# A change to a kernel

A Trainium2 kernel in raw Bass. Each change is traced through the code before it is run; then its result is given, and at the end why.

## The inputs

The reference program's inputs, by name, type and shape:

~~~text
x: float32 [2, 512, 128]
ctx_1024: float32 [2, 32, 128]
mask_BxS2_bk1: bool [2, 32]
mask_BxS2_bk0: bool [2, 32]
L0_xattn_Wq: float32 [128, 128]
L0_xattn_Wk: float32 [128, 128]
L0_xattn_Wv: float32 [128, 128]
L0_xattn_Wo: float32 [128, 128]
L0_ffn_gate_w: float32 [128, 8]
L0_ffn_sh_gate: float32 [128, 256]
L0_ffn_sh_up: float32 [128, 256]
L0_ffn_sh_down: float32 [256, 128]
L0_ffn_rt_gate: float32 [8, 128, 256]
L0_ffn_rt_up: float32 [8, 128, 256]
L0_ffn_rt_down: float32 [8, 256, 128]
L1_xattn_rms_scale: float32 [128]
L1_xattn_q_w: float32 [4, 128, 32]
L1_xattn_kv_w: float32 [2, 1, 128, 32]
L1_xattn_out_w: float32 [4, 32, 128]
L1_ffn_gate_w: float32 [128, 8]
L1_ffn_w1: float32 [8, 128, 512]
L1_ffn_b1: float32 [8, 512]
L1_ffn_w2: float32 [8, 512, 128]
L1_ffn_b2: float32 [8, 128]
~~~

## The kernel

This version passes the check below. Parts that the changes do not touch are left out, as marked.

~~~python
from contextlib import ExitStack
import numpy as np
import concourse.bass as bass
from concourse import mybir
ALU = mybir.AluOpType
ACT = mybir.ActivationFunctionType
F32 = mybir.dt.float32
F32R = mybir.dt.float32r
BF16 = mybir.dt.bfloat16
U8 = mybir.dt.uint8
U32 = mybir.dt.uint32
AX_X = mybir.AxisListType.X
P = 128
B, S, D = 2, 512, 128
T = S // P
SC = 32
H0, H1 = 16, 4
HD0, HD1 = D // H0, D // H1
E = 8
# ... lines 20 to 23 left out
U0 = E + 1
# ... lines 25 to 32 left out
ATT0 = dict(stats=0, normed=1, turned=2, scores01=2, sub01=3, scores23=3, sub23=4, sums=5, probs01=6, probs23=7,
            out=8, add=9, normed2=10, turned2=11, logits=11, route=12, _n=13)
ATT1 = dict(y=0, add_y=1, normed=2, turned=3, queries=3, rotate=4, scores=4, softmax=5, sums=6, probs=6, out=7,
            add=8, normed2=9, turned2=10, logits=10, route=11, weights=12, bias=13, _n=15)
BESIDE = {(0, 0): (0, 1), (0, 1): (2, 1), (1, 0): (2, 2)}
PA_ = dict(ctxT=0, wkT=64, wvT=192, wq=320, woT=448, bm0=576, bm0s=592, ident=608, _end=736)
PB_ = dict(qw=0, kw=128, vw=160, ow=192, rms=320, gate0=321, gate1=329, b1=337, bm1=369, bm1s=373,
           cosk=377, sink=409, iota=441, _end=449)
def two_moe_layers(nc, x, pack_a, pack_b, selectors, b2_rows, rope_q, ctx, masks, w0, w1, out):
    with ExitStack() as stack:
        def sb(name, shape, dt=F32):
            return stack.enter_context(nc.sbuf_tensor(name, shape, dt))
        def sem(name):
            return stack.enter_context(nc.semaphore(name))
        bank = [stack.enter_context(nc.psum_tensor(f"bank{i}", [P, 512], F32)) for i in range(8)]
        def tiles(ap):
            return ap.rearrange("p (t d) -> p t d", t=T)
        X = sb("X", [P, B, T, D])
# ... lines 51 to 57 left out
        ones1 = sb("ones1", [1, P], BF16)
# ... lines 59 to 62 left out
        VW0 = sb("VW0", [P, B, 4, D])
        zT = sb("zT", [P, S])
        Sc = sb("Sc", [P, T, H0, SC])
        PT = KVbd[:].rearrange("p k b h s -> p (k b h s)").rearrange("p (t c q) -> p t c q", t=T, c=4)
        mx0 = sb("mx0", [P, T, H0])
        sm0 = sb("sm0", [P, T, H0])
        rs0 = sb("rs0", [P, T, H0])
# ... lines 70 to 73 left out
        mn = sb("mn", [B * SC, D])
        mnT = sb("mnT", [P, B * SC])
# ... lines 76 to 84 left out
        VW1 = sb("VW1", [P, B, D])
        qr = sb("qr", [P, 2, S])
# ... lines 87 to 91 left out
        st = sb("st", [P, T, 6])
        mv = sb("mv", [P, T, 2])
        ve = sb("ve", [P, T])
# ... lines 95 to 101 stand in the diff
        top = sb("top", [P, T, 8])
        ix = sb("ix", [P, T, 8], U32)
# ... lines 104 to 112 left out
        cT16 = sb("cT16", [2 * E, B, S], F32R)
        selr = sb("selr", [2 * E, E, P], F32R)
        b2hi = sb("b2hi", [2 * E, D], F32R)
        b2lo = sb("b2lo", [2 * E, D], F32R)
        b2c = sb("b2c", [P, S])
# ... lines 118 to 128 left out
        hlo = sb("hlo", [P, HR, S], F32R)
        yT = sb("yT", [P, S])
# ... lines 131 to 133 left out
        acc = sb("acc", [P, S])
        ident = pa[:, PA_["ident"]:PA_["ident"] + P]
        def a_(name, n):
            return pa[:, PA_[name]:PA_[name] + n]
        def b_(name, n):
            return pb[:, PB_[name]:PB_[name] + n]
        def over_rows(ap, n):
            return ap.unsqueeze(1).to_broadcast([ap.shape[0], n, ap.shape[1]])
        def over_cols(ap, n):
            return ap.unsqueeze(2).to_broadcast([ap.shape[0], ap.shape[1], n])
        names = """pa_in pb_in sel_in b2_in rope_in ctx_in mask_in out_stored
            const_set maskb_set kv0_psum kbd0_set m0_psum m0_set vbd0_set vw0_psum vw0_set
            csq_set cve_set crs_set mn_set mnT_psum mnT_set rms1_set wts1_set kv1_psum kr_parts kr_set kvbd1_set
# ... lines 147 to 153 stand in the diff
            down0_done up_psum gelu_hi_set gelu_set hi1_set lo1_set down1_done cb_psum cbs_set ym_set acc_set
            accT_psum""".split()
        s = {n: sem(n) for n in names}
        x_in = [sem(f"x_in{g}") for g in range(B)]
        w_in = [sem(f"w_in{i}") for i in range(RAW)]
# ... lines 159 to 167 stand in the diff
            return 2 * C0 * ((n // E) * U0 + n % E + 2)
        def w1_free(e):
            units = min(U0, -(-(e + 1) * W1C // W0C))
# ... lines 171 to 176 stand in the diff
            if slot >= first and (slot - first) % every == 0:
                next(side, None)
        x_d = x.rearrange("b (p t) d -> b p (t d)", t=T)
        out_d = out.rearrange("b (p t) d -> b p (t d)", t=T)
# ... lines 181 to 189 stand in the diff
                    sp.dma_start(raw[:, w % RAW, 0:W0C], w0[w]).then_inc(w_in[w % RAW], 16)
                else:
                    sp.dma_start(raw[:, w % RAW, :], w1[w - U0]).then_inc(w_in[w % RAW], 16)
            for g in range(B):
                sp.wait_ge(s["x_updated"], x_count("o", g))
                sp.dma_start(out_d[g], X[:, g].rearrange("p t d -> p (t d)")).then_inc(s["out_stored"], 16)
            sp.wait_ge(s["out_stored"], 16 * B)
        @block.gpsimd
        def _(pool):
            nc.gpsimd.memset(neg_half[:], -0.5)
            nc.gpsimd.memset(ones1[:], 1.0).then_inc(s["const_set"], 1)
            pool.wait_ge(s["const_set"], 1)
            def power(stage, g):
                pool.wait_ge(s["ve_set"], ln_count(stage, g))
# ... lines 204 to 207 left out
            def weights_low(w):
                r = w % RAW
                if w < U0:
                    hi, lo, c = w0hi[:, w], w0lo[:, w], W0C
                    pool.wait_ge(s["w0hi_set"], w + 1)
                else:
                    hi, lo, c = w1hi[:, w - U0], w1lo[:, w - U0], W1C
                    pool.wait_ge(s["w1hi_set"], w - U0 + 1)
                pool.wait_ge(w_in[r], 16 * (w // RAW + 1))
                nc.gpsimd.tensor_tensor(lo, raw[:, r, 0:c], hi.bitcast(F32), ALU.subtract).then_inc(s["w_lo_set"], 1)
            def normalise0(g, t):
                pool.wait_ge(s["rs0_set"], g * T + t + 1)
                nc.gpsimd.tensor_tensor(Sc[:, t], Sc[:, t],
                                        over_cols(rs0[:, t], SC), ALU.mult).then_inc(s["p_norm"], 1)
            def attention0(g):
                for k in range(ATT0["_n"]):
                    if k == ATT0["stats"]:
                        power("a", g)
                    if k == ATT0["sums"]:
                        for t in range(T):
                            normalise0(g, t)
# ... lines 229 to 234 stand in the diff
            def attention1(g):
                for k in range(ATT1["_n"]):
                    if k == ATT1["add_y"]:
                        power("b", g)
                    if k == ATT1["rotate"]:
                        pool.wait_ge(s["q_sin"], g + 1)
                        nc.gpsimd.tensor_tensor(qr[:, 0], qr[:, 0], qr[:, 1], ALU.add).then_inc(s["q_set"], 1)
# ... lines 242 to 244 left out
                    if k == ATT1["add"]:
                        power("B", g)
                    yield
            def mask_x(n):
# ... lines 249 to 251 left out
                pool.wait_ge(s["ohs_set"], g + 1)
                if n >= 2:
                    pool.wait_ge(s["xmT_psum"], n - 1)
                nc.gpsimd.tensor_tensor(xm[:, n % 2], ZF[:, g], over_cols(ohs[:, g, :, e], D),
                                        ALU.mult).then_inc(s["xm_set"], 1)
            def add_y(n):
# ... lines 258 to 264 left out
                    pool.wait_ge(s["acc_set"], n)
                nc.gpsimd.tensor_tensor(acc[:], ym[:, n % 2], b2c[:] if e == 0 else acc[:],
# ... lines 267 to 275 stand in the diff
                    for c in range(C0):
                        tick(side, 0, g, u * C0 + c)
# ... lines 278 to 280 left out
                        if c == 1 and g == 0 and u + 3 < U0:
                            weights_low(u + 3)
                        if g == 1 and u * C0 + c in W1_AT0:
                            weights_low(U0 + W1_AT0[u * C0 + c])
            for g in range(B):
                side = attention1(1) if g == 0 else None
                for e in range(E):
                    for c in range(C1):
# ... lines 289 to 291 left out
                        if g == 0 and e * C1 + c in W1_AT1:
                            weights_low(U0 + W1_AT1[e * C1 + c])
            add_y(B * E - 1)
        @block.scalar
        def _(act):
            act.dma_start(pa[:], pack_a).then_inc(s["pa_in"], 16)
# ... lines 298 to 303 left out
            def copy(out_, in_):
                return nc.scalar.activation(out_, in_, ACT.Copy)
            def attention0(g):
                for k in range(ATT0["_n"]):
                    if k == ATT0["turned"]:
# ... lines 309 to 311 left out
                        copy(zT[:], bank[6][:]).then_inc(s["zaT_set"], 1)
                    if k == ATT0["sub23"]:
# ... lines 314 to 332 stand in the diff
                    if k == ATT0["route"]:
                        act.wait_ge(s["top_set"], T * r_count(0, g))
                        nc.scalar.activation(th[:], top[:, :, 0], ACT.Tanh, scale=0.5).then_inc(s["th_set"], 1)
                    if k == 1 and g == 1:
                        act.wait_ge(s["vw1_psum"], 1)
                        copy(VW1[:], bank[6][:, 0:B * D].rearrange("p (b d) -> p b d", b=B)).then_inc(s["vw1_set"], 1)
                    yield
            def attention1(g):
                for k in range(ATT1["_n"]):
                    if k == ATT1["y"]:
# ... lines 343 to 345 left out
                        copy(yT[:], bank[4][:]).then_inc(s["yT_set"], 1)
                    if k == ATT1["turned"]:
# ... lines 348 to 352 left out
                        copy(zT[:], bank[7][:]).then_inc(s["zaT_set"], 1)
# ... lines 354 to 362 left out
                    if k == ATT1["turned2"]:
                        act.wait_ge(s["zfT_psum"], r_count(1, g))
                        act.wait_ge(s["gu_psum"], 2 * (g * N0 + C0))
                        copy(zhi[:, g], bank[7][:]).then_inc(s["zhi_set"], 1)
                    if k == ATT1["route"]:
                        act.wait_ge(s["df_set"], g + 1)
                        nc.scalar.activation(th[:], df[:], ACT.Tanh, scale=0.5).then_inc(s["th_set"], 1)
                    if k == ATT1["weights"] + 1:
                        act.wait_ge(s["cT_psum"], g + 1)
                        copy(cT16[:, g], bank[7][0:2 * E, :]).then_inc(s["cT_set"], 1)
                    if k == ATT1["bias"] + 1:
# ... lines 374 to 376 left out
                        copy(b2c[:], bank[6][:]).then_inc(s["b2c_set"], 1)
                    yield
            def masked_high(n):
# ... lines 380 to 382 left out
                copy(xmhi[:, n % 2], bank[5][:]).then_inc(s["xmhi_set"], 1)
            def hidden_high(i):
# ... lines 385 to 387 left out
                copy(hhi[:, i % HR], h[:, i % HB]).then_inc(s["hhi_set"], 1)
            def weights1_high(e):
                w = U0 + e
                act.wait_ge(w_in[w % RAW], 16 * (w // RAW + 1))
                act.wait_ge(s["down0_done"], w1_free(e))
                copy(w1hi[:, e], raw[:, w % RAW, :]).then_inc(s["w1hi_set"], 1)
# ... lines 394 to 404 stand in the diff
                copy(b2hi[:], b2[:]).then_inc(s["b2hi_set"], 1)
            folded_keys(0)
            for _ in attention0(0):
                pass
            for g in range(B):
                side = attention1(0) if g else attention0(1)
                for u in range(U0):
                    for c in range(C0):
                        i = g * N0 + u * C0 + c
                        tick(side, 0, g, u * C0 + c)
                        act.wait_ge(s["gu_psum"], 2 * i + 1)
# ... lines 416 to 422 stand in the diff
                        if g == 1 and u * C0 + c in W1_AT0:
                            weights1_high(W1_AT0[u * C0 + c])
            hidden_high(B * N0 - 1)
            nc.scalar.preload_act_table(ACT.Gelu)
            for g in range(B):
                side = attention1(1) if g == 0 else None
                for e in range(E):
                    for c in range(C1):
# ... lines 431 to 446 left out
                        if c == 2:
# ... lines 448 to 451 left out
                            copy(cbs[:, n % 2], bank[5][:]).then_inc(s["cbs_set"], 1)
                        if g == 0 and e * C1 + c in W1_AT1:
                            weights1_high(W1_AT1[e * C1 + c])
# ... lines 455 to 463 stand in the diff
                    v.bn_aggr(mv[:, t], st[:, t]).then_inc(s["aggr_set"], 1)
                dve.wait_ge(s["aggr_set"], n * T)
                if stage == "b":
                    v.tensor_scalar(ve[:], mv[:, :, 1], 1.0 + RMS_EPS, RMS_EPS * LN_EPS, ALU.mult,
                                    ALU.add).then_inc(s["ve_set"], 1)
                else:
                    v.tensor_scalar(ve[:], mv[:, :, 1], LN_EPS, None, ALU.add).then_inc(s["ve_set"], 1)
            def normalise(stage, g, out_):
                dve.wait_ge(s["rstd_set"], ln_count(stage, g))
                for t in range(T):
                    last = v.tensor_scalar(out_[:, t], X[:, g, t], mv[:, t, 0:1], rstd[:, t:t + 1],
                                           ALU.subtract, ALU.mult)
                last.then_inc(s["za_set" if stage in "ab" else "zf_set"], 1)
            def setup0():
                dve.wait_ge(s["mask_in"], 16)
                for k, fill in enumerate((MASKED0, MASKED1)):
                    last = v.tensor_scalar(maskb[:, k], mask_u8[:, k], -1.0, fill, ALU.add, ALU.mult)
                last.then_inc(s["maskb_set"], 1)
                dve.wait_ge(s["kv0_psum"], 1)
                blocks_of_keys(0)
            def blocks_of_keys(b):
                v.tensor_tensor(Kbd[:, b], over_rows(bank[7][:, b * SC:(b + 1) * SC], H0),
                                over_cols(a_("bm0s", H0), SC), ALU.mult).then_inc(s["kbd0_set"], 1)
            def setup0_rest():
                blocks_of_keys(1)
                for b in range(B):
                    last = v.tensor_tensor(Vbd[:, b], over_rows(bank[7][:, (B + b) * SC:(B + b + 1) * SC], H0),
                                           over_cols(a_("bm0", H0), SC), ALU.mult)
                last.then_inc(s["vbd0_set"], 1)
            def setup1_weights():
                dve.wait_ge(s["ctx_in"], 16)
                v.tensor_tensor(csq[:], ctx_sb[:], ctx_sb[:], ALU.mult).then_inc(s["csq_set"], 1)
                dve.wait_ge(s["csq_set"], 1)
                v.reduce_sum(cms[:], csq[:], AX_X).then_inc(s["csq_set"], 1)
# ... lines 498 to 503 stand in the diff
                half = HD1 // 2
                v.tensor_scalar(wq1[:], q4, rms1[:], None, ALU.mult)
                v.tensor_scalar(wq1s[:, :, 0:half], q4[:, :, half:HD1], rms1[:], None, ALU.mult)
                v.tensor_scalar(wq1s[:, :, half:HD1], q4[:, :, 0:half], rms1[:], None, ALU.mult)
                kw = b_("kw", HD1)
                v.tensor_scalar(wk1[:], over_rows(kw, H1), rms1[:], None, ALU.mult)
                v.tensor_scalar(wk1s[:, :, 0:half], over_rows(kw[:, half:HD1], H1), rms1[:], None, ALU.mult)
                v.tensor_scalar(wk1s[:, :, half:HD1], over_rows(kw[:, 0:half], H1), rms1[:], None, ALU.mult)
                v.tensor_scalar(wv1[:], over_rows(b_("vw", HD1), H1), rms1[:], None,
                                ALU.mult).then_inc(s["wts1_set"], 1)
            def setup1_keys():
                dve.wait_ge(s["kv1_psum"], 1)
                kv = bank[2][:, 0:3 * B * SC].rearrange("p (k b s) -> p k b s", k=3, b=B)
                v.tensor_tensor(kr[:, 0], kv[:, 0], over_rows(b_("cosk", SC), B), ALU.mult)
                v.tensor_tensor(kr[:, 1], kv[:, 1], over_rows(b_("sink", SC), B), ALU.mult).then_inc(s["kr_parts"], 1)
                dve.wait_ge(s["kr_parts"], 1)
                v.tensor_tensor(kr[:, 2], kr[:, 0], kr[:, 1], ALU.add).then_inc(s["kr_set"], 1)
                for b in range(B):
                    v.tensor_tensor(Vbd1[:, b], over_rows(kv[:, 2, b], H1), over_cols(b_("bm1", H1), SC), ALU.mult)
                dve.wait_ge(s["kr_set"], 1)
                for b in range(B):
                    last = v.tensor_tensor(Kbd1[:, b], over_rows(kr[:, 2, b], H1), over_cols(b_("bm1s", H1), SC),
# ... lines 526 to 542 stand in the diff
                dve.wait_ge(s["lg_psum"], n)
                v.tensor_copy(lg[:], bank[6][:, 0:T * E].rearrange("p (t e) -> p t e", t=T)).then_inc(s["lg_set"], 1)
                dve.wait_ge(s["lg_set"], n)
                for t in range(T):
                    v.max(top[:, t], lg[:, t]).then_inc(s["top_set"], 1)
                for t in range(T):
                    dve.wait_ge(s["top_set"], (n - 1) * T + t + 1)
                    last = v.max_index(ix[:, t], top[:, t], lg[:, t])
                last.then_inc(s["ix_set"], 1)
                if layer:
                    v.tensor_tensor(df[:], top[:, :, 0], top[:, :, 1], ALU.subtract).then_inc(s["df_set"], 1)
                dve.wait_ge(s["ix_set"], n)
                v.tensor_copy(ixf[:], ix[:, :, 0:2]).then_inc(s["ixf_set"], 1)
                dve.wait_ge(s["ixf_set"], n)
                v.tensor_tensor(oh[:], over_rows(b_("iota", E), T), over_cols(ixf[:, :, 0], E),
                                ALU.is_equal).then_inc(s["oh_set"], 1)
# ... lines 559 to 570 stand in the diff
                        dve.wait_ge(x_in[g], 16)
                        statistics("a", g)
                        if g == 0:
                            setup0()
                    if k == ATT0["normed"]:
                        if g:
                            dve.wait_ge(s["zaT_psum"], g)
# ... lines 578 to 611 stand in the diff
                        route(0, g)
                        dve.wait_ge(s["th_set"], r_count(0, g))
                        v.tensor_scalar(sc[:, :, 0], th[:], 0.5, 0.5, ALU.mult, ALU.add).then_inc(s["sc_set"], 1)
# ... lines 615 to 622 stand in the diff
                    if k == ATT1["add_y"]:
                        dve.wait_ge(s["yT_psum"], g + 1)
                        add_x(g, bank[6][:])
                        dve.wait_ge(s["x_updated"], x_count("f", g))
                        statistics("b", g)
# ... lines 628 to 638 left out
                    if k == ATT1["softmax"]:
                        dve.wait_ge(s["l1_psum"], g + 1)
                        logits = bank[6][:].rearrange("p (n s) -> p n s", s=SC)
                        v.reduce_max(mx1[:], logits, AX_X).then_inc(s["mx1_set"], 1)
# ... lines 643 to 645 left out
                        v.tensor_tensor(S1[:], logits, over_cols(mx1[:], SC), ALU.subtract).then_inc(s["s1_sub"], 1)
                    if k == ATT1["sums"]:
                        dve.wait_ge(s["s1_exp"], g + 1)
                        v.reduce_sum(sm1[:], S1[:], AX_X).then_inc(s["sm1_set"], 1)
                        dve.wait_ge(s["sm1_set"], g + 1)
                        v.reciprocal(rs1[:], sm1[:]).then_inc(s["rs1_set"], 1)
# ... lines 652 to 686 left out
            def masked_low(n):
# ... lines 688 to 690 left out
                v.tensor_tensor(xmlo[:, n % 2], bank[5][:], xmhi[:, n % 2].bitcast(F32),
                                ALU.subtract).then_inc(s["xmlo_set"], 1)
            def hidden_low(i):
# ... lines 694 to 696 left out
                v.tensor_tensor(hlo[:, i % HR], h[:, i % HB], hhi[:, i % HR].bitcast(F32),
                                ALU.subtract).then_inc(s["hlo_set"], 1)
            for _ in attention0(0):
                pass
            dve.wait_ge(s["b2hi_set"], 1)
            v.tensor_tensor(b2lo[:], b2[:], b2hi[:].bitcast(F32),
                            ALU.subtract).then_inc(s["b2lo_set"], 1)
            for g in range(B):
                side = attention1(0) if g else attention0(1)
                for u in range(U0):
                    for c in range(C0):
                        i = g * N0 + u * C0 + c
                        tick(side, 0, g, u * C0 + c)
                        if c == 0 and g == 0 and u + 3 < U0:
# ... lines 711 to 713 left out
                        if i >= HB:
                            dve.wait_ge(s["hhi_set"], i - HB + 1)
# ... lines 716 to 722 stand in the diff
            hidden_low(B * N0 - 1)
            def weigh_y(n):
# ... lines 725 to 729 left out
            for g in range(B):
                side = attention1(1) if g == 0 else None
                for e in range(E):
                    for c in range(C1):
# ... lines 734 to 745 left out
                        v.tensor_tensor(hlo[:, j % HR], h[:, j % HB], hhi[:, j % HR].bitcast(F32),
                                        ALU.subtract).then_inc(s["lo1_set"], 1)
# ... lines 748 to 754 left out
        def _(pe):
            mm, tr = nc.tensor.matmul, nc.tensor.transpose
            def product(out_, hi, lo, xhi, xlo, start, stop):
                mm(out_, hi, xhi, start=start, stop=False)
                mm(out_, hi, xlo, start=False, stop=False)
                return mm(out_, lo, xhi, start=False, stop=stop)
            def transpose_tiles(dst, src):
                for t in range(T):
# ... lines 763 to 792 stand in the diff
                    if k == 0 and g == 1:
                        pe.wait_ge(s["kvbd1_set"], 1)
                        pe.wait_ge(s["lg_set"], 1)
                        for b in range(B):
                            last = mm(bank[6][:, b * D:(b + 1) * D], Vbd1[:, b].rearrange("p h s -> p (h s)"),
                                      b_("ow", D), start=True, stop=True)
                        last.then_inc(s["vw1_psum"], 1)
                    if k == ATT0["normed"]:
# ... lines 801 to 803 left out
                        transpose_tiles(bank[6], ZA).then_inc(s["zaT_psum"], 1)
                    if k == ATT0["scores01"]:
# ... lines 806 to 812 stand in the diff
                        scores0(g, 1)
                    if k == ATT0["scores23"]:
# ... lines 815 to 819 left out
                    if k == ATT0["probs01"]:
                        transpose_probs0(g, 0)
# ... lines 822 to 836 stand in the diff
                        pe.wait_ge(s["zf_set"], r_count(0, g))
                        transpose_tiles(bank[7], ZF[:, g]).then_inc(s["zfT_psum"], 1)
                    if k == ATT0["logits"]:
                        logits(0, g)
                    yield
            def setup0_keys():
                pe.wait_ge(s["pa_in"], 16)
                mm(bank[7][:, 0:B * SC], a_("wkT", D), a_("ctxT", B * SC), start=True, stop=True)
                mm(bank[7][:, B * SC:2 * B * SC], a_("wvT", D), a_("ctxT", B * SC), start=True,
                   stop=True).then_inc(s["kv0_psum"], 1)
                fold_keys(0)
            def fold_keys(b):
                pe.wait_ge(s["kbd0_set"], b + 1)
                mm(bank[b][:], a_("wq", D), Kbd[:, b].rearrange("p h s -> p (h s)"), start=True,
                   stop=True).then_inc(s["m0_psum"], 1)
            def fold_values():
                pe.wait_ge(s["vbd0_set"], 1)
                for b in range(B):
                    for c in range(4):
                        last = mm(bank[2 + b][:, c * D:(c + 1) * D],
                                  Vbd[:, b, 4 * c:4 * c + 4].rearrange("p h s -> p (h s)"), a_("woT", D),
                                  start=True, stop=True)
# ... lines 859 to 865 stand in the diff
                    last = mm(bank[2][:, k * B * SC:(k + 1) * B * SC], w[:].rearrange("p h d -> p (h d)"), mnT[:],
                              start=True, stop=True)
                last.then_inc(s["kv1_psum"], 1)
            def attention1(g):
                for k in range(ATT1["_n"]):
                    if k == ATT1["y"]:
# ... lines 872 to 874 left out
                        else:
                            pe.wait_ge(s["lg_set"], B)
                        for t in range(T):
                            last = tr(bank[6][:, t * P:(t + 1) * P], yT[:, t * P:(t + 1) * P], ident)
                        last.then_inc(s["yT_psum"], 1)
# ... lines 880 to 882 left out
                    if k == ATT1["queries"]:
                        pe.wait_ge(s["zaT_set"], B + g + 1)
                        pe.wait_ge(s["x_updated"], x_count("f", g))
                        mm(bank[6][:], wq1[:].rearrange("p h d -> p (h d)"), zT[:], start=True,
# ... lines 887 to 889 left out
                    if k == ATT1["scores"]:
                        pe.wait_ge(s["q_set"], g + 1)
                        for t in range(T):
# ... lines 893 to 895 left out
                            last = mm(o, ones1[:], over_rows(maskb[:, 1, g * SC:(g + 1) * SC], H1), start=False,
                                      stop=True)
                        last.then_inc(s["l1_psum"], 1)
                    if k == ATT1["probs"]:
                        pe.wait_ge(s["p1_norm"], g + 1)
                        for t in range(T):
                            last = tr(bank[7][:, t * P:(t + 1) * P],
                                      S1[:, t * H1:(t + 1) * H1].rearrange("p h s -> p (h s)"), ident)
                        last.then_inc(s["p1T_psum"], 1)
                    if k == ATT1["out"]:
                        pe.wait_ge(s["p1T_set"], g + 1)
                        for t in range(T):
                            last = mm(bank[6][:, t * D:(t + 1) * D], P1T[:, t], VW1[:, g], start=True, stop=True)
                        last.then_inc(s["o1_psum"], 1)
                    if k == ATT1["normed2"]:
                        pe.wait_ge(s["zf_set"], r_count(1, g))
                        transpose_tiles(bank[7], ZF[:, g]).then_inc(s["zfT_psum"], 1)
                    if k == ATT1["logits"]:
                        logits(1, g)
                    if k == ATT1["weights"]:
                        pe.wait_ge(s["c16_set"], g + 1)
                        pe.wait_ge(s["zlo_set"], r_count(1, g))
                        for t in range(T):
                            last = tr(bank[7][0:2 * E, t * P:(t + 1) * P], c16[:, t].bitcast(F32), ident)
                        last.then_inc(s["cT_psum"], 1)
                    if k == ATT1["bias"]:
                        pe.wait_ge(s["cT_set"], g + 1)
                        pe.wait_ge(s["b2lo_set"], 1)
                        mm(bank[6][:], b2hi[:], cT16[:, g], start=True, stop=False)
                        mm(bank[6][:], b2lo[:], cT16[:, g], start=False, stop=True).then_inc(s["b2_psum"], 1)
                    yield
            def transpose_sum(g):
# ... lines 928 to 930 left out
                else:
                    pe.wait_ge(s["x_updated"], x_count("o", 0))
                for t in range(T):
                    last = tr(bank[6][:, t * P:(t + 1) * P], acc[:, t * P:(t + 1) * P], ident)
                last.then_inc(s["accT_psum"], 1)
            def transpose_masked(n):
                pe.wait_ge(s["xm_set"], n + 1)
                if n:
                    pe.wait_ge(s["xmlo_set"], n)
                transpose_tiles(bank[5], xm[:, n % 2]).then_inc(s["xmT_psum"], 1)
            def down0(i):
                g, r = divmod(i, N0)
                u, c = divmod(r, C0)
                pe.wait_ge(s["hlo_set"], i + 1)
                if r == 0 and g:
                    pe.wait_ge(s["yT_set"], g)
                o = 2 * I0 + c * D
                product(bank[4][:], w0hi[:, u, o:o + D], w0lo[:, u, o:o + D], hhi[:, i % HR], hlo[:, i % HR],
                        r == 0, r == N0 - 1).then_inc(s["down0_done"], 1)
            def down1(j):
                n, c = divmod(j, C1)
                pe.wait_ge(s["lo1_set"], j + 1)
                if c == 0:
                    if n >= 2:
                        pe.wait_ge(s["ym_set"], n - 1)
                    elif n == 1:
                        pe.wait_ge(s["yT_set"], B)
                o = F1 + c * D
# ... lines 959 to 964 stand in the diff
            pe.wait_ge(s["m0_set"], B)
            pe.wait_ge(s["vw0_set"], B)
            for g in range(B):
                side = attention1(0) if g else attention0(1)
                for u in range(U0):
                    for c in range(C0):
# ... lines 971 to 975 left out
                        elif c == 0:
                            pe.wait_ge(s["zlo_set"], g + 1)
                        n = g * E + u - 1
                        xhi, xlo = (zhi[:, g], zlo[:, g]) if u == 0 else (xmhi[:, n % 2], xmlo[:, n % 2])
                        if i >= 2:
                            pe.wait_ge(s["h_set"], i - 1)
                        elif i == 1:
                            pe.wait_ge(s["kvbd1_set"], 1)
                        for k in range(2):
# ... lines 985 to 991 stand in the diff
                        tick(side, 0, g, u * C0 + c)
            for g in range(B):
                side = attention1(1) if g == 0 else None
                for e in range(E):
                    for c in range(C1):
                        j = g * N1 + e * C1 + c
                        n = g * E + e
                        if c == 0 and g == 0:
                            pe.wait_ge(s["w_lo_set"], U0 + e + 1)
                        if c == 0 and e == 0:
                            pe.wait_ge(s["zlo_set"], r_count(1, g))
# ... lines 1003 to 1008 left out
                        product(bank[j % 3][:], w1hi[:, e, c * P:(c + 1) * P], w1lo[:, e, c * P:(c + 1) * P], zhi[:, g],
                                zlo[:, g], True, True).then_inc(s["up_psum"], 1)
# ... lines 1011 to 1081 left out
~~~

## The check

Each version is built for the chip and then run in the instruction-level simulator with its race detector on. The run must end, and the outputs must be finite and agree with the reference within bounds. A version can fail by a data race, a semaphore race, a deadlock, NaN or inf, wrong values, a read of memory that it has not written, or a refusal by the build. The simulator fills memory that was never written with NaN and refuses most reads of bytes that still belong to an earlier tile. The race detector takes semaphore waits and drains, with what follows from them, as order. Queue order serves between TensorE's matmuls and transposes, except in the row-tile case below; on another engine it does not order a compute instruction's write after an earlier compute instruction's read, whatever the distance. It also counts as data races, when nothing orders them, two engines on one PSUM bank and 32-partition quadrant, reads included; two matmuls from different row tiles of one tiling mode into one bank and quadrant; and two Pool instructions in which different Q7 cores both read or both write the same 16 partitions, the cores being counted from each operand's start partition. A wait on an engine's compute instruction covers its earlier compute instructions. Most reads of SBUF or PSUM bytes last written under another tensor's name are refused, padding included.

## Change 1, to the kernel above

~~~diff
--- before.py
+++ after.py
@@ -95,7 +95,7 @@
         rstd = sb("rstd", [P, T])
         ZA = sb("ZA", [P, T, D])
         ZF = sb("ZF", [P, B, T, D])
-        zF32 = sb("zF32", [P, S])
+        gates = sb("gates", [P, 2, 2 * E], F32R)
         zhi = sb("zhi", [P, B, S], F32R)
         zlo = sb("zlo", [P, B, S], F32R)
         lg = sb("lg", [P, T, E])
@@ -147,7 +147,7 @@
             vw1_psum vw1_set sel_set b2hi_set b2lo_set
             stats_set aggr_set ve_set rstd_set za_set zf_set x_updated
             zaT_psum zaT_set s_psum mx0_set s_sub s_exp sm0_set rs0_set p_norm pT_psum pT_set o_psum
-            zfT_psum zhi_set zlo_set zF32_set lg_psum lg_set top_set ix_set ixf_set oh_set th_set sc_set ohs_set
+            zfT_psum zhi_set zlo_set gates_hi_set gates_set lg_psum lg_set top_set ix_set ixf_set oh_set th_set sc_set ohs_set
             yT_set yT_psum q_psum q_sin q_set l1_psum mx1_set s1_sub s1_exp sm1_set rs1_set p1_norm p1T_psum
             p1T_set o1_psum df_set sc1_set oh2_set ohw_set cmb_set c16hi_set c16_set cT_psum cT_set b2_psum b2c_set
             w0hi_set w1hi_set w_lo_set xm_set xmT_psum xmhi_set xmlo_set gu_psum silu_set h_set hhi_set hlo_set
@@ -159,9 +159,13 @@
         X_ORDER = [("a", 0), ("a", 1), ("f", 0), ("b", 0), ("f", 1), ("b", 1), ("o", 0), ("o", 1)]
         LN_ORDER = [("a", 0), ("A", 0), ("a", 1), ("A", 1), ("b", 0), ("B", 0), ("b", 1), ("B", 1)]
         def x_count(stage, g):
-            return X_ORDER.index((stage, g)) + 1
+            return T * (X_ORDER.index((stage, g)) + 1)
         def ln_count(stage, g):
             return LN_ORDER.index((stage, g)) + 1
+        def scores_bank(g, t):
+            return bank[6 + t % 2 if g else 4 + t]
+        def out_bank(g):
+            return bank[6 if g else 0]
         def r_count(layer, g):
             return layer * B + g + 1
         def gu_after(n):
@@ -171,6 +175,8 @@
             return N0 + units * C0
         W1_AT0 = {w1_free(e) - N0 + LAG0 + 1: e for e in range(E) if w1_free(e) - N0 + LAG0 + 1 < N0}
         W1_AT1 = {3 + 2 * k: e for k, e in enumerate(sorted(set(range(E)) - set(W1_AT0.values())))}
+        def turns_masked(g, u, c):
+            return u + 1 < U0 and c == (1 if g == u == 0 else 0)
         def tick(side, layer, g, slot, behind=0):
             first, every = BESIDE.get((layer, g), (slot + 1, 1))
             first += behind if every > 1 else 0
@@ -181,9 +187,11 @@
         block = stack.enter_context(nc.Block())
         @block.sync
         def _(sp):
-            for g in range(B):
-                sp.dma_start(X[:, g].rearrange("p t d -> p (t d)"), x_d[g]).then_inc(x_in[g], 16)
+            sp.dma_start(X[:, 0].rearrange("p t d -> p (t d)"), x_d[0]).then_inc(x_in[0], 16)
+            sp.wait_ge(s["pa_in"], 16)
             for w in range(U0 + E):
+                if w == 2:
+                    sp.dma_start(X[:, 1].rearrange("p t d -> p (t d)"), x_d[1]).then_inc(x_in[1], 16)
                 if w >= RAW:
                     sp.wait_ge(s["w_lo_set"], w - RAW + 1)
                 if w < U0:
@@ -229,6 +237,7 @@
                         if g == 0:
                             weights_low(0)
                             context_power()
+                            weights_low(1)
                     if k == ATT0["add"]:
                         power("A", g)
                     yield
@@ -267,9 +276,8 @@
                                         ALU.add).then_inc(s["acc_set"], 1)
             for _ in attention0(0):
                 pass
-            weights_low(1)
+            weights_low(2)
             mask_x(0)
-            weights_low(2)
             for g in range(B):
                 side = attention1(0) if g else attention0(1)
                 for u in range(U0):
@@ -314,19 +322,22 @@
                         for t in range(T):
                             act.wait_ge(s["s_sub"], g * T + t + 1)
                             nc.scalar.activation(Sc[:, t], Sc[:, t], ACT.Exp).then_inc(s["s_exp"], 1)
-                        if g == 0:
-                            setup_later()
-                        nc.scalar.preload_act_table(ACT.Silu)
+                        if g:
+                            nc.scalar.preload_act_table(ACT.Silu)
+                        else:
+                            setup_products()
                     for kk, t0 in ((ATT0["probs01"] + 1, 0), (ATT0["probs23"] + 1, 2)):
                         if k == kk:
                             for t in (t0, t0 + 1):
                                 act.wait_ge(s["pT_psum"], g * T + t + 1)
                                 if g and t == 0:
-                                    act.wait_ge(s["o_psum"], g)
-                                copy(PT[:, t], tiles(bank[6 + t % 2][:])).then_inc(s["pT_set"], 1)
+                                    act.wait_ge(s["o_psum"], g * T)
+                                copy(PT[:, t], tiles(scores_bank(g, t)[:])).then_inc(s["pT_set"], 1)
                     if k == ATT0["add"] and g == 0:
                         act.wait_ge(s["mnT_psum"], 1)
-                        copy(mnT[:], bank[0][:, 0:B * SC]).then_inc(s["mnT_set"], 1)
+                        copy(mnT[:], bank[1][:, 0:B * SC]).then_inc(s["mnT_set"], 1)
+                        nc.scalar.preload_act_table(ACT.Silu)
+                        setup_later()
                     if k == ATT0["turned2"]:
                         act.wait_ge(s["zfT_psum"], r_count(0, g))
                         copy(zhi[:, g], bank[7][:]).then_inc(s["zhi_set"], 1)
@@ -394,11 +405,12 @@
             def folded_keys(b):
                 act.wait_ge(s["m0_psum"], b + 1)
                 copy(M0[:, b], bank[b][:]).then_inc(s["m0_set"], 1)
-            def setup_later():
+            def setup_products():
                 for b in range(B):
                     act.wait_ge(s["vw0_psum"], b + 1)
                     copy(VW0[:, b], tiles(bank[2 + b][:])).then_inc(s["vw0_set"], 1)
                 folded_keys(1)
+            def setup_later():
                 act.wait_ge(s["sel_in"], 16)
                 copy(selr[:].rearrange("k e p -> k (e p)"), sel).then_inc(s["sel_set"], 1)
                 act.wait_ge(s["b2_in"], 16)
@@ -416,7 +428,7 @@
                         if i >= 2:
                             act.wait_ge(s["h_set"], i - 1)
                         nc.scalar.activation(sg[:, i % 2], bank[2 * (i % 2)][:], ACT.Silu).then_inc(s["silu_set"], 1)
-                        if c == 0 and u + 1 < U0:
+                        if turns_masked(g, u, c):
                             masked_high(g * E + u)
                         if i:
                             hidden_high(i - 1)
@@ -455,9 +467,14 @@
         @block.vector
         def _(dve):
             v = nc.vector
-            def statistics(stage, g):
+            def statistics(stage, g, added=None):
                 n = ln_count(stage, g)
                 for t in range(T):
+                    if added is not None:
+                        dve.wait_ge(s["o_psum"], g * T + t + 1)
+                        v.tensor_tensor(X[:, g, t], X[:, g, t], tiles(added)[:, t],
+                                        ALU.add).then_inc(s["x_updated"], 1)
+                        dve.wait_ge(s["x_updated"], x_count("a", g) - T + t + 1)
                     v.bn_stats(st[:, t], X[:, g, t]).then_inc(s["stats_set"], 1)
                 for t in range(T):
                     dve.wait_ge(s["stats_set"], (n - 1) * T + t + 1)
@@ -498,6 +515,10 @@
                 dve.wait_ge(s["csq_set"], 2)
                 v.tensor_scalar(cve[:], cms[:], 1.0 / D, RMS_EPS, ALU.mult, ALU.add).then_inc(s["cve_set"], 1)
                 dve.wait_ge(s["pb_in"], 16)
+                v.tensor_copy(gates[:, 0], b_("gate0", 2 * E)).then_inc(s["gates_hi_set"], 1)
+                dve.wait_ge(s["gates_hi_set"], 1)
+                v.tensor_tensor(gates[:, 1], b_("gate0", 2 * E), gates[:, 0].bitcast(F32),
+                                ALU.subtract).then_inc(s["gates_set"], 1)
                 v.tensor_scalar(rms1[:], b_("rms", 1), 1.0, None, ALU.add).then_inc(s["rms1_set"], 1)
                 dve.wait_ge(s["rms1_set"], 1)
                 q4 = b_("qw", P).rearrange("p (h d) -> p h d", h=H1)
@@ -526,17 +547,13 @@
                                            ALU.mult)
                 last.then_inc(s["kvbd1_set"], 1)
             def add_x(g, src):
-                v.tensor_tensor(X[:, g], X[:, g], tiles(src), ALU.add).then_inc(s["x_updated"], 1)
+                v.tensor_tensor(X[:, g], X[:, g], tiles(src), ALU.add).then_inc(s["x_updated"], T)
             def weights_high(w):
                 dve.wait_ge(w_in[w % RAW], 16 * (w // RAW + 1))
                 v.tensor_copy(w0hi[:, w], raw[:, w % RAW, 0:W0C]).then_inc(s["w0hi_set"], 1)
             def split_rows(layer, g):
                 n = r_count(layer, g)
-                dve.wait_ge(s["zfT_psum"], n)
-                if n > 1:
-                    dve.wait_ge(s["lg_psum"], n - 1)
                 dve.wait_ge(s["zhi_set"], n)
-                v.tensor_copy(zF32[:], bank[7][:]).then_inc(s["zF32_set"], 1)
                 v.tensor_tensor(zlo[:, g], bank[7][:], zhi[:, g].bitcast(F32), ALU.subtract).then_inc(s["zlo_set"], 1)
             def route(layer, g):
                 n = r_count(layer, g)
@@ -559,12 +576,20 @@
             def less_maximum0(g, t):
                 n = g * T + t
                 dve.wait_ge(s["s_psum"], n + 1)
-                scores = bank[6 + t % 2][:].rearrange("p (h s) -> p h s", h=H0)
+                scores = scores_bank(g, t)[:].rearrange("p (h s) -> p h s", h=H0)
                 v.reduce_max(mx0[:, t], scores, AX_X).then_inc(s["mx0_set"], 1)
                 dve.wait_ge(s["mx0_set"], n + 1)
                 if g:
                     dve.wait_ge(s["pT_psum"], (g - 1) * T + t + 1)
                 v.tensor_tensor(Sc[:, t], scores, over_cols(mx0[:, t], SC), ALU.subtract).then_inc(s["s_sub"], 1)
+            def sums0(g, t):
+                n = g * T + t
+                dve.wait_ge(s["s_exp"], n + 1)
+                v.reduce_sum(sm0[:, t], Sc[:, t], AX_X).then_inc(s["sm0_set"], 1)
+                dve.wait_ge(s["sm0_set"], n + 1)
+                if g:
+                    dve.wait_ge(s["p_norm"], (g - 1) * T + t + 1)
+                v.reciprocal(rs0[:, t], sm0[:, t]).then_inc(s["rs0_set"], 1)
             def attention0(g):
                 for k in range(ATT0["_n"]):
                     if k == ATT0["stats"]:
@@ -578,34 +603,36 @@
                         normalise("a", g, ZA)
                         if g == 0:
                             setup0_rest()
-                    for kk, t0 in ((ATT0["sub01"], 0), (ATT0["sub23"], 2)):
-                        if k == kk:
-                            less_maximum0(g, t0)
-                            less_maximum0(g, t0 + 1)
+                    if k == ATT0["sub01"]:
+                        less_maximum0(g, 0)
+                        less_maximum0(g, 1)
+                    if k == ATT0["sub23"]:
+                        less_maximum0(g, 2)
+                        if g == 0:
+                            sums0(g, 0)
+                        less_maximum0(g, 3)
                     if k == ATT0["sums"]:
-                        for t in range(T):
-                            n = g * T + t
-                            dve.wait_ge(s["s_exp"], n + 1)
-                            v.reduce_sum(sm0[:, t], Sc[:, t], AX_X).then_inc(s["sm0_set"], 1)
-                            dve.wait_ge(s["sm0_set"], n + 1)
-                            if g:
-                                dve.wait_ge(s["p_norm"], (g - 1) * T + t + 1)
-                            v.reciprocal(rs0[:, t], sm0[:, t]).then_inc(s["rs0_set"], 1)
+                        for t in range(0 if g else 1, T):
+                            sums0(g, t)
                         if g == 0:
                             weights_high(0)
                             setup1_weights()
                             weights_high(1)
                             weights_high(2)
                     if k == ATT0["add"]:
-                        dve.wait_ge(s["o_psum"], g + 1)
-                        add_x(g, bank[6][:])
-                        dve.wait_ge(s["x_updated"], x_count("a", g))
-                        statistics("A", g)
                         if g == 0:
                             dve.wait_ge(s["crs_set"], 1)
                             v.tensor_scalar(mn[:], ctx_sb[:], crs[:], None, ALU.mult).then_inc(s["mn_set"], 1)
+                            statistics("A", g, added=out_bank(g)[:])
+                        else:
+                            dve.wait_ge(s["o_psum"], (g + 1) * T)
+                            add_x(g, out_bank(g)[:])
+                            dve.wait_ge(s["x_updated"], x_count("a", g))
+                            statistics("A", g)
                     if k == ATT0["normed2"]:
                         normalise("A", g, ZF[:, g])
+                        if g == 0:
+                            setup1_keys()
                     if k == ATT0["turned2"]:
                         split_rows(0, g)
                     if k == ATT0["route"]:
@@ -615,8 +642,6 @@
                         dve.wait_ge(s["sc_set"], g + 1)
                         dve.wait_ge(s["oh_set"], r_count(0, g))
                         v.tensor_tensor(ohs[:, g], oh[:], over_cols(sc[:, :, 0], E), ALU.mult).then_inc(s["ohs_set"], 1)
-                        if g == 0:
-                            setup1_keys()
                     yield
             def attention1(g):
                 for k in range(ATT1["_n"]):
@@ -716,7 +741,7 @@
                             dve.wait_ge(s["hlo_set"], i - HB + 1)
                         v.tensor_tensor(h[:, i % HB], sg[:, i % 2], bank[2 * (i % 2) + 1][:],
                                         ALU.mult).then_inc(s["h_set"], 1)
-                        if c == 0 and u + 1 < U0:
+                        if turns_masked(g, u, c):
                             masked_low(g * E + u)
                         if i:
                             hidden_low(i - 1)
@@ -763,30 +788,47 @@
                     last = tr(dst[:, t * P:(t + 1) * P], src[:, t], ident)
                 return last
             def scores0(g, t):
-                if t >= 2:
+                if g and t >= 2:
                     pe.wait_ge(s["s_sub"], g * T + t - 1)
+                elif g == 0 and t == 3:
+                    pe.wait_ge(s["vbd0_set"], 1)
                 elif g and t == 1:
                     pe.wait_ge(s["zlo_set"], g)
-                o = bank[6 + t % 2][:]
+                o = scores_bank(g, t)[:]
                 mm(o, zT[:, t * P:(t + 1) * P], M0[:, g], start=True, stop=False)
                 mm(o, ones1[:], over_rows(maskb[:, 0, g * SC:(g + 1) * SC], H0), start=False,
                    stop=True).then_inc(s["s_psum"], 1)
             def transpose_probs0(g, t):
                 pe.wait_ge(s["p_norm"], g * T + t + 1)
-                if t < 2:
+                if t < 2 or g == 0:
                     pe.wait_ge(s["s_sub"], g * T + T)
                 else:
                     pe.wait_ge(s["pT_set"], g * T + t - 1)
                 for c in range(4):
-                    last = tr(bank[6 + t % 2][:, c * P:(c + 1) * P], Sc[:, t, 4 * c:4 * c + 4].rearrange("p h s -> p (h s)"), ident)
+                    last = tr(scores_bank(g, t)[:, c * P:(c + 1) * P], Sc[:, t, 4 * c:4 * c + 4].rearrange("p h s -> p (h s)"), ident)
                 last.then_inc(s["pT_psum"], 1)
+            def output0(g, t):
+                pe.wait_ge(s["vw0_set"], B)
+                pe.wait_ge(s["m0_set"], 1)
+                pe.wait_ge(s["pT_set"], g * T + t + 1)
+                if g and t == 0:
+                    pe.wait_ge(s["pT_set"], (g + 1) * T)
+                for c in range(4):
+                    last = mm(out_bank(g)[:, t * D:(t + 1) * D], PT[:, t, c], VW0[:, g, c], start=(c == 0),
+                              stop=(c == 3))
+                last.then_inc(s["o_psum"], 1)
             def logits(layer, g):
                 n = r_count(layer, g)
-                pe.wait_ge(s["zF32_set"], n)
+                pe.wait_ge(s["zlo_set"], n)
+                pe.wait_ge(s["gates_set"], 1)
                 pe.wait_ge(s["x_updated"], x_count("b" if layer else "a", g))
+                ghi, glo = (gates[:, k, layer * E:(layer + 1) * E] for k in range(2))
                 for t in range(T):
-                    last = mm(bank[6][:, t * E:(t + 1) * E], zF32[:, t * P:(t + 1) * P],
-                              b_("gate1" if layer else "gate0", E), start=True, stop=True)
+                    hi, lo = (z[:, g, t * P:(t + 1) * P] for z in (zhi, zlo))
+                    o = bank[6][:, t * E:(t + 1) * E]
+                    mm(o, hi, ghi, start=True, stop=False)
+                    mm(o, hi, glo, start=False, stop=False)
+                    last = mm(o, lo, ghi, start=False, stop=True)
                 last.then_inc(s["lg_psum"], 1)
             def attention0(g):
                 for k in range(ATT0["_n"]):
@@ -806,7 +848,6 @@
                         pe.wait_ge(s["zaT_set"], g + 1)
                         if g == 0:
                             pe.wait_ge(s["m0_set"], 1)
-                            pe.wait_ge(s["vbd0_set"], 1)
                             pe.wait_ge(s["maskb_set"], 1)
                             pe.wait_ge(s["const_set"], 1)
                         scores0(g, 0)
@@ -822,15 +863,12 @@
                         transpose_probs0(g, 1)
                     if k == ATT0["probs23"]:
                         transpose_probs0(g, 2)
+                        if g == 0:
+                            output0(g, 0)
                         transpose_probs0(g, 3)
                     if k == ATT0["out"]:
-                        pe.wait_ge(s["vw0_set"], B)
-                        pe.wait_ge(s["pT_set"], (g + 1) * T)
-                        for t in range(T):
-                            for c in range(4):
-                                last = mm(bank[6][:, t * D:(t + 1) * D], PT[:, t, c], VW0[:, g, c], start=(c == 0),
-                                          stop=(c == 3))
-                        last.then_inc(s["o_psum"], 1)
+                        for t in range(0 if g else 1, T):
+                            output0(g, t)
                         if g == 0:
                             context1()
                     if k == ATT0["normed2"]:
@@ -859,7 +897,8 @@
                     last.then_inc(s["vw0_psum"], 1)
             def context1():
                 pe.wait_ge(s["mn_set"], 1)
-                tr(bank[0][:, 0:B * SC], mn[:], ident[0:B * SC, 0:B * SC]).then_inc(s["mnT_psum"], 1)
+                pe.wait_ge(s["m0_set"], B)
+                tr(bank[1][:, 0:B * SC], mn[:], ident[0:B * SC, 0:B * SC]).then_inc(s["mnT_psum"], 1)
                 pe.wait_ge(s["mnT_set"], 1)
                 pe.wait_ge(s["wts1_set"], 1)
                 for k, w in enumerate((wk1, wk1s, wv1)):
@@ -959,6 +998,9 @@
                 e = n % E
                 product(bank[3 + n % 2][:], w1hi[:, e, o:o + D], w1lo[:, e, o:o + D], hhi[:, j % HR], hlo[:, j % HR],
                         c == 0, c == C1 - 1).then_inc(s["down1_done"], 1)
+            pe.wait_ge(s["const_set"], 1)
+            for _ in range(8):
+                mm(bank[5][:], ones1[:], over_rows(ones1[:], T), start=True, stop=True)
             setup0_keys()
             for _ in attention0(0):
                 pass
@@ -985,7 +1027,7 @@
                             o = k * I0 + c * P
                             product(bank[2 * (i % 2) + k][:], w0hi[:, u, o:o + P], w0lo[:, u, o:o + P], xhi, xlo, True,
                                     True).then_inc(s["gu_psum"], 1)
-                        if c == 0 and u + 1 < U0:
+                        if turns_masked(g, u, c):
                             transpose_masked(g * E + u)
                         if i >= LAG0:
                             down0(i - LAG0)
~~~

### Trace

1. The hunks, in order.
   - SBUF: `zF32` (2048 bytes per partition) goes and `gates` (128 bytes, F32R) comes, so space shrinks.
   - Semaphores: `zF32_set` goes; `gates_hi_set` and `gates_set` come.
   - `x_count` is scaled by T=4. `scores_bank`, `out_bank` and `turns_masked` are new.
   - SP: waits for `pa_in`; the load of X[:,1] moves to w == 2.
   - Pool: `weights_low(1)` and `weights_low(2)` move earlier.
   - ACT: probabilities come from `scores_bank`; `o_psum` counts by T; mnT comes from bank 1; setup is split in two; the Silu preload moves for g=0.
   - DVE: `statistics` gains `added`; `gates` is built; `add_x` increments by T; the zF32 copy goes; `sums0` is factored out; `setup1_keys` moves earlier.
   - PE: scores for g=0 use banks 4 to 7; output for g=0 goes to bank 0, one increment per t; logits become three F32R products; mnT goes to bank 1; eight warm-up matmuls write bank 5.

2. Counts of `x_updated`. `X_ORDER` starts ("a",0), ("a",1), ("f",0), giving 4, 8, 12. For ("a",0), `statistics` increments four times by 1 and waits `x_count("a", g) - T + t + 1` = 1, 2, 3, 4. Every other update through `add_x` adds 4 at once. All increments shown are on DVE and the totals agree. For `o_psum`, g=0 gives 1 to 4 and g=1 gives 5 to 8; ACT waits for `g * T` = 4 and DVE for g=1 waits for 8. These agree. The Trainium skill speaks of compute increments of 1; nothing shown rejects 4.

3. SP and weights. Can `sp.wait_ge(s["pa_in"], 16)` block for ever? ACT issues pa as its first DMA, so no. X[:,1] is issued before any RAW wait of w == 2, and DVE waits for `x_in[g]`. On Pool, `weights_low(1)` needs `w0hi_set` 2. DVE reaches `weights_high(1)` after `setup1_weights`, which as printed waits on nothing from that Pool call; lines 498 to 503 are partly left out. `weights_low(2)` needs 3, which the same sums step supplies. The sequence 0, 1, 2 is kept.

4. Scores for g=0 in banks 4, 5, 6, 7. Bank 5 holds warm-up results, written by PE earlier on the same queue; `ones1` is covered by `const_set`. Bank 6 held zaT, and PE has waited `zaT_set`. Bank 7 held keys and values read by DVE; t == 3 waits `vbd0_set`, whose increment follows both key-block reads, and a wait covers earlier instructions of that engine. `transpose_probs0` for g=0 waits `s_sub` 4, so all four banks have been read by DVE before PE rewrites them. Closed.

5. Does `sums0(0, 0)` before `less_maximum0(0, 3)` form a cycle? It waits `s_exp` 1; ACT needs only `s_sub` 1, already given. Pool's in-place normalisation of Sc[:,0] waits `rs0_set` 1, which follows `sm0_set` 1, hence the sum's read. No cycle and no overlap.

6. Context products. `tr(bank[1]...)` follows `m0_set` B, so ACT has read M0[1] from bank 1. ACT copies mnT at step 9, after the PT copies, and PE waits `mnT_set`. Bank 2 was released by `vw0_set` B in `output0`. DVE's `setup1_keys` at normed2 waits `kv1_psum`, which needs `mn_set`, `mnT_set` and `wts1_set`. DVE issues `mn` before its additions, so PE's context work is not held by them. No cycle.

7. Logits. `gates` is written by DVE as F32R: high by `tensor_copy`, low by the subtraction after `gates_hi_set`. The 16 columns from gate0 end at 337, within pb. PE waits `zlo_set` and `gates_set`; zhi precedes zlo through `zhi_set`. The three products per t accumulate before the next t starts, so clearing the bank's written-bits does not disturb an open group. Bank 7's reads by ACT and DVE are covered by `zlo_set`.

8. Output for g=0 in bank 0. At probs23 PE runs `output0(g, 0)`, then `transpose_probs0(g, 3)`, and at out it runs t = 1, 2, 3. Each issues four matmuls into `out_bank(g)[:, t * D:(t + 1) * D]` and increments `o_psum`. The four column ranges are 0:128, 128:256, 256:384 and 384:512, which at 4 bytes fill exactly one 2 KiB bank, on all 128 partitions. Its waits are `vw0_set` 2, `m0_set` 1 and `pT_set` t+1. None is a DVE signal about reads of bank 0.

9. The DVE side is `statistics("A", g, added=out_bank(g)[:])`. With t=0 it executes `dve.wait_ge(s["o_psum"], g * T + t + 1)`, that is 1, then a `tensor_tensor` reading columns 0:128 of bank 0. Only `output0(0, 0)` is then known complete. PE may still be writing columns 128:256 of the same bank and the same four quadrants. At t=1 the wait is 2, while t=2 and t=3 are uncovered; at t=2 the wait is 3, while t=3 is uncovered. Only the last trip is clear.

10. Does another wait order the first read after PE's last write? Before it DVE waits `crs_set`. Pool's context power comes after its four normalisations, so this can imply `p_norm` 4. It cannot imply output t=3, which also needs a PE transpose, an ACT copy (`pT_set` 4) and then four matmuls. `mn_set` is DVE's own signal to PE, and PE waits for it only in `context1()`, after all outputs. `stats_set` and `x_updated` for t=0 come from DVE itself, and PE waits `x_updated` only later, at logits.

11. Does the reverse order hold, with PE's write of t=1 after DVE's read of t=0? `output0(0, 1)` waits only `pT_set` 2, from ACT's copies, which depend on exponentials and normalisation and not on this addition. Neither direction exists, so read t=0 and writes t=1 to 3 are unordered. Disjoint columns do not help: the Trainium skill on PSUM says any two of PE, ACT and DVE on one bank and quadrant at once collide, whichever bytes they touch, and that guarding is by bank and quadrant. The removed form waited for one increment after all sixteen matmuls; for g=1 the wait of 8 keeps that.

12. Remaining places. Gate and up products later reuse bank 0 after logits' `x_updated` 4, which covers the additions. Bank 4 and bank 5 are released by `pT_set` 4. `turns_masked` moves the first masked tile from c=0 to c=1 on PE, ACT and DVE alike, still before u=1. PT's first rewrite for g=1 waits `o_psum` 4. ACT's Silu preload now follows the g=0 copies. No further fault appears in the printed lines.

13. Weighing. No refusal or deadlock was found ahead of the bank fault. The missing order between DVE's per-tile additions and PE's remaining writes to bank 0 comes from the semaphore graph itself, so it is present on every schedule, even if DVE's weight work often delays the read past PE's writes. The forecast is a data race reported as a PSUM bank conflict on bank 0 in the first group's output.

Verdict before the run: it fails with a data race (chance of passing: 6 in 100).

### Result

The version failed with a data race.

~~~text
PsumBankConflict: PSUM bank conflict (core 0): DVE READ(bank0) and the earlier PE WRITE(bank0) both use PSUM bank 0, partitions 0-31, and nothing orders them: the earlier instruction is PE instruction #64 and engine DVE is only synchronized with PE instructions through #48.
Prior Instruction I-2230 :  PE Matmult out=[dt.float32@bank0_set+384:[[512, 128], [1, 128]]] in=[dt.float32@VW0_set+384:[[1024, 128], [1, 128]], dt.float32@KVbd_set+1920:[[2048, 128], [1, 128]]] start_tensor_calc=False stop_tensor_calc=True tile_size=(128, 128) tile_position=(0, 0)  update:S[o_psum]++1
Current Instruction I-1072 : DVE TensorTensor wait:S[o_psum]>=1 out=[dt.float32@X_set:[[1024, 128], [1, 128]]] in=[dt.float32@X_set:[[1024, 128], [1, 128]], dt.float32@bank0_set:[[512, 128], [1, 128]]] op=AluOpType.add  update:S[x_updated]++1
~~~

## Trying a fix

Steps 8 to 11 found it. DVE's add, waiting `o_psum` 1, knows PE through #48; #64, the matmul at column 384, closes t=3 after four transposes and twelve matmuls. The read must wait for all four tiles' `o_psum`, as g=1 already does.

~~~diff
--- before.py
+++ after.py
@@ -472,5 +472,5 @@
                 for t in range(T):
                     if added is not None:
-                        dve.wait_ge(s["o_psum"], g * T + t + 1)
+                        dve.wait_ge(s["o_psum"], (g + 1) * T)
                         v.tensor_tensor(X[:, g, t], X[:, g, t], tiles(added)[:, t],
                                         ALU.add).then_inc(s["x_updated"], 1)
~~~

Every addition now follows `o_psum` 4, so all of PE's output writes to bank 0 precede DVE's first read; the later reuse waits `x_updated` 4. No count changes, and per-tile additions and statistics stay. The four outputs need only ACT, Pool and earlier DVE work, and `mn_set` still precedes the wait, so no cycle forms. A second fault hidden behind this one, in the left-out lines or the new logits, remains the main risk. Chance of passing: 84 in 100.

The patched version passed the check.

The run confirms that waiting for all four `o_psum` increments removes the conflict; it was not run on a chip. The patch cures the fault and gives up the overlap of g=0's first additions with the later output tiles. The cause's "after four transposes and twelve matmuls" counts #64 itself: eleven precede it. The forecast's "need only ACT, Pool and earlier DVE work" omits PE's own `transpose_probs0`.

## Why change 1 failed

The rule comes from the check's text and the Trainium skill on PSUM: two engines on one bank and 32-partition quadrant must be ordered, even at disjoint columns. Before the change, one increment after all sixteen matmuls protected the addition.

The skill reports `PSUM_COLLISION` and wrong data for overlapping accesses, so a chip is exposed. Whether the two overlap in time there was not run.

The trace in hindsight. Right forecast and right cause. Steps 8 to 11 decided it.

Step 3 is false in "lines 498 to 503 are partly left out". The diff prints all six of those lines, and `setup1_weights` contains no wait on the Pool call.

Step 10's remark that `crs_set` can imply `p_norm` 4 rests on `context_power`, whose body is not printed; the finding does not need it.

Step 11's "waits only `pT_set` 2" is too narrow: `output0(0, 1)` also waits `vw0_set` 2 and `m0_set` 1, as step 8 lists. Neither depends on the add, so the conclusion stands.

Step 12's "now follows the g=0 copies" holds for the `PT` and `mnT` copies but not for all: the copies in `setup_later()` and that of `zhi[:, 0]` come after the Silu preload. The race does not turn on it.

The result settles step 13's main claim. The patched version differs in one wait, so it keeps `scores_bank`, `sums0` and the split gates, and the check accepted them together; none was tested alone.

To carry over. When a wait for a whole PSUM result is split into one wait per tile, check that the producer's later tiles do not lie in the same bank and quadrants as the tile being read, or that another wait orders the two; disjoint columns are not enough.
